# A change to a kernel

A Trainium2 kernel in raw Bass. Each change is traced through the code before it is run; then its result is given, and at the end why.

## The inputs

The reference program's inputs, by name, type and shape:

~~~text
x: float32 [3125, 256]
src: int32 [50000]
dst: int32 [50000]
edge_weight: float32 [50000]
edge_weight_n2: float32 [50000]
L0_gnn_W1: float32 [4, 64, 256]
L0_gnn_a1: float32 [4, 128]
L0_gnn_W2: float32 [256, 256]
L0_gnn_a2: float32 [512]
L1_gnn_gamma: float32 [256]
L1_gnn_beta: float32 [256]
L1_gnn_W_in: float32 [256, 256]
L1_gnn_b_in: float32 [256]
L1_gnn_W_out: float32 [256, 256]
L1_gnn_b_out: float32 [256]
L1_gnn_W_x2i: float32 [512, 512]
L1_gnn_b_x2i: float32 [512]
L1_gnn_W_h2h: float32 [256, 512]
~~~

## The kernel

This version passes the check below. Parts that the changes do not touch are left out, as marked.

~~~python
import concourse.bass as bass
from concourse import mybir
from contextlib import ExitStack, contextmanager
F32, I32, BF16, U32 = mybir.dt.float32, mybir.dt.int32, mybir.dt.bfloat16, mybir.dt.uint32
ALU, ACT, AX = mybir.AluOpType, mybir.ActivationFunctionType, mybir.AxisListType
N, D, E = 3125, 256, 50000
HEADS, HID = 4, 64
TN = 125
NT = N // TN
CH = 128
SH = 14
EC = 392
EP = EC * CH
IQ, IP = 4, 104
NI = IQ * IP
G = 8
NG = NI // G
RB = 16
RING = 8
# ... lines 20 to 24 left out
assert NI >= EC + NT - 1 and EC % (2 * SH) == 0 and EP >= E
class Chain:
    def __init__(self, eng, sem):
        self.eng, self.sem, self.done, self.here, self.turn, self.per = eng, sem, 0, 0, None, 0
    def step(self, ins):
        ins.then_inc(self.sem, 1)
        self.here += 1
    def wait(self, back=0):
        n = self.done + self.here - back
        self.eng.wait_ge(self.sem, n if self.turn is None else self.turn * self.per + n)
    def __call__(self, ins):
        self.step(ins)
        self.wait()
    @contextmanager
    def loop(self, turns, per):
        self.done, self.here = self.done + self.here, 0
        with self.eng.Fori(0, turns) as i:
            self.turn, self.per = i, per
            yield i
            assert self.here == per, (self.here, per)
        self.turn, self.done, self.here = None, self.done + turns * per, 0
# ... lines 46 to 49 left out
def turns_of(eng, turns, chain=None, per=0):
    if chain is None:
        with eng.Fori(0, turns) as i:
            yield i
    else:
        with chain.loop(turns, per) as i:
            yield i
def alternate(eng, count, step, chain=None, per=0):
    with turns_of(eng, count // 2, chain, 2 * per) as i:
        step(i * 2, 0, i)
        step(i * 2 + 1, 1, i)
    if count % 2:
        step(count - 1, 0, count // 2)
def skewed(eng, count, ahead, behind, chain=None, per=0):
    ahead(0, 0, 0)
    pairs = (count - 1) // 2
    with turns_of(eng, pairs, chain, 2 * per) as i:
        ahead(i * 2 + 1, 1, i)
        behind(i * 2, 0, i)
        ahead(i * 2 + 2, 0, i + 1)
        behind(i * 2 + 1, 1, i)
    n = 2 * pairs
    if count - 1 > n:
        ahead(n + 1, 1, pairs)
        behind(n, 0, pairs)
        behind(n + 1, 1, pairs)
    else:
        behind(n, 0, pairs)
def build(nc, x, src, dst, edge_weight, edge_weight_n2, W1, a1, W2, a2, gamma, beta,
          W_in, b_in, W_out, b_out, W_x2i, b_x2i, W_h2h, out):
    ctx = ExitStack()
    with ctx:
        held = []
        def sem(name):
            held.append(nc.alloc_semaphore(name=name))
            return held[-1]
        def end_stage():
            with nc.Block() as block:
                @block.gpsimd
                def _(pool):
# ... lines 90 to 99 left out
        def sb(name, shape, dt=F32, scope=ctx):
            return scope.enter_context(nc.sbuf_tensor(name, shape, dt))
# ... lines 102 to 106 left out
        row_local = dram("row_local", (NI * CH,), BF16)
        row_other = dram("row_other", (NI * CH,), BF16)
# ... lines 109 to 112 left out
        bank = [ctx.enter_context(nc.psum_tensor(f"bank{i}", [128, 512], F32)) for i in range(8)]
        part = sb("part", [128, 1])
        col = sb("col", [128, 128])
# ... lines 116 to 123 left out
        acc = sb("acc", [TN, NT * (D + HEADS)])
        w_aug = [sb(f"w_aug{i}", [128, KD, D + 2 * HEADS]) for i in range(2)]
        cnt_s = sb("cnt_s", [128, NT])
        cnt_d = sb("cnt_d", [128, NT])
        place_i = sb("place_i", [128, EC], I32)
        rec_s = sb("rec_s", [128, EC, 4])
        stage_p = sb("stage_p", [128, 2, SH], I32)
        stage_r = sb("stage_r", [128, 2, SH, 4])
        disorder = sb("disorder", [1, 1], I32)
        def item_arrays(name):
            return {"local": sb(name + "_local", [128, NI]), "index": sb(name + "_index", [128, NI], I32),
                    "weight": sb(name + "_weight", [128, NI]), "tiles": sb(name + "_tiles", [1, NI], I32)}
        it_s, it_d = item_arrays("src"), item_arrays("dst")
        high = sb("high", [128, NI])
        same_f = sb("same_f", [IP, IQ * CH])
        same_b = sb("same_b", [IP, IQ * CH])
        link = sb("link", [IP, 4])
# ... lines 141 to 147 stand in the diff
        spread = sb("spread", [TN, NT])
        w_all = sb("w_all", [128, NI * HEADS])
        def scatter(name, pool, rec, to, first, last, ready=None):
            s_stage, s_turn = sem(name + "_stage"), sem(name + "_turn")
            s_free = [sem(name + f"_free{h}") for h in range(2)]
            flat = rec[:].rearrange("p j f -> p (j f)")
            def half(g, r, h, first_use):
                if not first_use:
                    pool.wait_ge(s_free[h], r * (16 * SH))
                at = (g * 2 + h) * SH
                nc.gpsimd.tensor_copy(stage_p[:, h, :], place_i[:, bass.ds(at, SH)]).then_inc(s_stage, 1)
                nc.gpsimd.tensor_copy(stage_r[:, h, :, :].rearrange("p a f -> p (a f)"),
                                      flat[:, bass.ds(at * 4, SH * 4)]).then_inc(s_stage, 1)
                pool.wait_ge(s_stage, r * 4 + (2 * h + 2))
                pool.sem_inc(s_turn, 1)
                for k in range(SH):
                    nc.gpsimd.indirect_dma_start(to, bass.IndirectOffsetOnAxis(ap=stage_p[:, h, k:k + 1], axis=0),
# ... lines 165 to 167 left out
            with pool.Fori(1, last - first) as r:
                for h in range(2):
                    half(r + first, r, h, False)
            for h in range(2):
                pool.wait_ge(s_free[h], (last - first) * 16 * SH)
        def sort_digit(c, rec, digit, low):
            v = nc.vector
            c(v.tensor_scalar(digit[:], rec[:, :, 0], 1.0 / TN, -0.496, ALU.mult, ALU.add))
            c(v.tensor_scalar(digit[:], digit[:], ROUND, ROUND, ALU.add, ALU.subtract))
            c(v.tensor_scalar(digit[:], digit[:], float(NT - 1), None, ALU.min))
# ... lines 178 to 192 stand in the diff
                c(v.tensor_copy(cnt[:, 0:buckets], bank[0][:, 128:128 + buckets]))
                c(v.tensor_tensor_scan(incl[:, 0:buckets], cnt[:, 0:buckets], cnt[:, 0:buckets], 0.0, ALU.add, ALU.bypass))
                c(v.tensor_tensor(off[:, 0:buckets], incl[:, 0:buckets], cnt[:, 0:buckets], ALU.subtract))
                c(v.scalar_tensor_tensor(off[:, 0:buckets], off[:, 0:buckets], -1.0, bank[0][:, 0:buckets], ALU.add, ALU.add))
                c(v.memset(place[:], 0.0))
                def mark(b, i):
                    c.step(v.tensor_scalar(equal[:, i, :], digit[:], col[:, bass.ds(b, 1)], None, ALU.is_equal))
                def count(b, i):
                    c.step(v.tensor_tensor_scan(run[:, i, :], equal[:, i, :], equal[:, i, :], off[:, bass.ds(b, 1)], ALU.add, ALU.bypass))
                def take(i):
                    c.step(v.copy_predicated(place[:], equal[:, i, :].bitcast(U32), run[:, i, :]))
                with c.loop(buckets // 2, 6) as i:
                    mark(i * 2, 0)
                    c.wait(1)
                    mark(i * 2 + 1, 1)
                    c.wait(1)
                    count(i * 2, 0)
                    c.wait(1)
                    count(i * 2 + 1, 1)
                    c.wait(1)
                    dve.sem_inc(s_turn, 1)
                    take(0)
                    c.wait(0)
                    dve.sem_inc(s_turn, 1)
                    take(1)
                c.wait()
                mark(buckets - 1, 0)
                c.wait()
                count(buckets - 1, 0)
                c.wait()
                take(0)
                c.wait()
                c(v.tensor_copy(place_i[:], place[:]))
            def tensor(pe, buckets):
                pe.wait_ge(s_tot, 1)
                nc.tensor.matmul(bank[0][:, 0:buckets], below[:], tot[:, 0:buckets], start=True, stop=True)
                nc.tensor.matmul(bank[0][:, 128:128 + buckets], ones[:], tot[:, 0:buckets], start=True, stop=True)
                pe.drain().then_inc(s_sum, 1)
            return vector, tensor
        with ExitStack() as scope:
            rec_d = sb("rec_d", [128, EC, 4], F32, scope)
            src_i = sb("src_i", [128, EC], I32, scope)
            dst_i = sb("dst_i", [128, EC], I32, scope)
            next_i = sb("next_i", [128, EC], I32, scope)
# ... lines 237 to 243 stand in the diff
            falls = sb("falls", [128, 1], F32, scope)
            falls1 = sb("falls1", [1, 1], F32, scope)
            w_nat = [sb(f"w_nat{i}", [128, KD, D], F32, scope) for i in range(2)]
            a_blk = [sb(f"a_blk{i}", [128, KD, 2 * HEADS], F32, scope) for i in range(2)]
            tmp = (digit, equal, run, place, tot, cnt, incl, off)
            s_iota, s_const, s_x, s_pad, s_in, s_c = (sem(k) for k in ("iota", "const", "in_x", "pad", "in_edges", "order_c"))
            s_w, s_rd, s_recd, s_fl, s_fm, s_wt = (sem(k) for k in ("in_w", "rec_d_out", "rec_d_made", "falls_v", "falls_m", "w_trans"))
            rank_v, rank_t = rank("rank", tmp)
            with nc.Block() as block:
                @block.sync
                def _(sp):
                    full = E // EC
                    rest = E - full * EC
                    sp.wait_ge(s_pad, 1)
                    loads = 0
                    for t, a, shift in ((src_i, src, 0), (dst_i, dst, 0), (wgt_s, edge_weight_n2, 0), (wgt_d, edge_weight, 0),
                                        (next_i, dst, 1)):
                        sp.dma_start(t[0:full, :], a[shift:shift + full * EC].rearrange("(p j) -> p j", j=EC)).then_inc(s_in, 16)
                        sp.dma_start(t[full:full + 1, 0:rest - shift],
                                     a[shift + full * EC:E].rearrange("(o j) -> o j", o=1)).then_inc(s_in, 16)
                    sp.dma_start(x_sb[:], x.rearrange("(t p) d -> p t d", p=TN)).then_inc(s_x, 16)
                    with nc.allow_non_contiguous_dma(reason="a few hundred words"):
                        for i, (W, a, heads) in enumerate(((W1.rearrange("h o i -> (h o) i"), a1, HEADS),
# ... lines 267 to 269 left out
                            hid = D // heads
                            for half in range(2):
                                for h in range(heads):
                                    for k in range(KD):
                                        lo, hi = max(h * hid, k * 128), min((h + 1) * hid, (k + 1) * 128)
                                        if lo < hi:
                                            sp.dma_start(a_blk[i][lo - k * 128:hi - k * 128, k, half * heads + h:half * heads + h + 1],
# ... lines 277 to 285 left out
                def _(pool):
                    for t, pattern, per in ((part, [[0, 1]], 1), (col, [[1, 128]], 0), (item_no, [[1, IQ]], IQ)):
# ... lines 288 to 290 left out
                def _(dve):
# ... lines 292 to 306 left out
                    c(v.tensor_scalar(ident[:], col[:], part[:], None, ALU.is_equal))
                    c(v.tensor_scalar(below[:], col[:], part[:], None, ALU.is_gt))
                    v.drain().then_inc(s_const, 1)
                    dve.wait_ge(s_in, 160)
                    for rec, key, other, weight in ((rec_s, src_i, dst_i, wgt_s), (rec_d, dst_i, src_i, wgt_d)):
                        c.step(v.tensor_copy(rec[:, :, 0], key[:]))
                        c.step(v.tensor_copy(rec[:, :, 1], other[:]))
                        c.step(v.tensor_copy(rec[:, :, 2], weight[:]))
                    c.wait()
                    v.drain().then_inc(s_recd, 1)
                    c(v.tensor_tensor(equal[:, 0, :], dst_i[:], next_i[:], ALU.is_gt))
# ... lines 318 to 326 stand in the diff
                    c(v.tensor_copy(cnt_d[:], bank[1][:, 128:128 + NT]))
                    c(v.tensor_scalar(falls1[:], bank[1][0:1, 0:1], 1.0, None, ALU.min))
                    c(v.tensor_copy(disorder[:], falls1[:]))
                    rank_v(dve, c, rec_s, False, NT)
                    c(v.tensor_copy(cnt_s[:], cnt[:, 0:NT]))
                @block.tensor
                def _(pe):
                    pe.wait_ge(s_fl, 1)
                    nc.tensor.matmul(bank[1][:, 0:1], ones[:], falls[:], start=True, stop=True).then_inc(s_fm, 1)
                    pe.wait_ge(s_fl, 2)
                    nc.tensor.matmul(bank[1][:, 128:128 + NT], ones[:], tot[:, 0:NT], start=True, stop=True).then_inc(s_fm, 1)
                    rank_t(pe, NT)
                    pe.wait_ge(s_wt, 1)
                    for i, heads in enumerate((HEADS, 1)):
                        for k in range(KD):
                            for m in range(KD):
                                nc.tensor.transpose(bank[2 + 3 * i + k][:, m * 128:(m + 1) * 128], w_nat[i][:, m, k * 128:(k + 1) * 128], ident[:])
                        for k in range(KD):
                            for m in range(KD):
                                nc.tensor.matmul(bank[4 + 3 * i][:, k * 2 * heads:(k + 1) * 2 * heads], w_nat[i][:, m, k * 128:(k + 1) * 128],
                                                 a_blk[i][:, m, 0:2 * heads], start=(m == 0), stop=(m == KD - 1))
                    pe.drain().then_inc(s_wt, 1)
                @block.scalar
                def _(act):
                    act.wait_ge(s_wt, 2)
                    for i, heads in enumerate((HEADS, 1)):
                        for k in range(KD):
                            nc.scalar.activation(w_aug[i][:, k, 0:D], bank[2 + 3 * i + k][:, 0:D], ACT.Copy)
                            nc.scalar.activation(w_aug[i][:, k, D:D + 2 * heads], bank[4 + 3 * i][:, k * 2 * heads:(k + 1) * 2 * heads], ACT.Copy)
            end_stage()
            rec_u = rec_d
            place_keep = sb("place_keep", [128, EC], I32, scope)
            s_c, s_pl, s_sc, s_re = (sem(k) for k in ("sort_c", "sort_places", "sort_scattered", "sort_reload"))
            passes = [rank(f"rank{i}", tmp) for i in range(2)]
            with nc.Block() as block:
# ... lines 362 to 381 left out
                def _(pool):
                    flag = pool.value_load(disorder[0:1, 0:1], min_val=0, max_val=1)
                    with pool.If(flag != 0):
                        for i in range(2):
                            pool.wait_ge(s_pl, i + 1)
                            scatter(f"sort{i}", pool, rec_u, rec_dst if i else rec_half, 0, EC // (2 * SH))
# ... lines 388 to 396 left out
        def items(block, scope, name, which, recs, counts, it, attention):
# ... lines 398 to 405 left out
            rows = sb(name + "_rows", [IP, IQ, CH * 4], F32, scope)
            loc = sb(name + "_loc", [IP, IQ, CH], F32, scope)
            oth = sb(name + "_oth", [IP, IQ, CH], F32, scope)
            wg = sb(name + "_wg", [IP, IQ, CH], F32, scope)
            hi = sb(name + "_hi", [IP, IQ, CH], F32, scope)
            lo = sb(name + "_lo", [IP, IQ, CH], F32, scope)
            loc_b = sb(name + "_loc_b", [IP, IQ, CH], BF16, scope)
            lo_b = sb(name + "_lo_b", [IP, IQ, CH], BF16, scope)
            prev = sb(name + "_prev", [IP, 2], F32, scope)
            whole = sb(name + "_whole", [IP, 2], F32, scope)
            s_c, s_j, s_rows, s_t, s_tl, s_rw, s_tr, s_ed, s_b = (sem(name + k) for k in (
                "_c", "_j", "_rows", "_t", "_tl", "_rw", "_tr", "_ed", "_b"))
# ... lines 418 to 420 left out
            def _(dve):
# ... lines 422 to 478 left out
                for b, to in ((0, it["local"]), (1, it["index"]), (2, it["weight"]), (3, high)):
                    if b == 3 and not attention:
                        continue
                    v.tensor_copy(to[:].rearrange("e (p q) -> e q p", q=IQ),
                                  bank[b][:, 0:NI].rearrange("e (q p) -> e q p", q=IQ))
            @block.gpsimd
            def _(pool):
                pool.wait_ge(s_j, 1)
                for q in range(IQ):
                    nc.gpsimd.indirect_dma_start(rows[:, q, :], None, recs.rearrange("(c s) f -> c (s f)", s=CH),
                                                 bass.IndirectOffsetOnAxis(ap=jcol_i[:, q:q + 1], axis=0)).then_inc(s_rows, 16)
            @block.sync
            def _(sp):
# ... lines 492 to 494 left out
                sp.dma_start(it["tiles"][:], tile_tab[which].rearrange("(o n) -> o n", o=1)).then_inc(s_tl, 16)
                if attention:
# ... lines 497 to 500 left out
                    for i, q, s in ((0, IQ - 1, CH - 1), (1, 0, 0)):
# ... lines 502 to 508 left out
            def _(pe):
                pe.wait_ge(s_rw, 1)
                for b, t in enumerate((loc, oth, wg, hi)):
                    for q in range(IQ):
                        nc.tensor.transpose(bank[b][:, q * IP:(q + 1) * IP], t[:, q, :], ident[0:IP, 0:IP])
                pe.drain().then_inc(s_tr, 1)
        def row_stats(block, name):
# ... lines 516 to 518 left out
            def _(dve):
                c = Chain(dve, s_c)
                v = nc.vector
                with dve.Fori(0, NT) as t:
                    v.bn_stats(stats[:, bass.ds(t * 6, 6)], x_flat[:, bass.ds(t * D, D)])
# ... lines 524 to 526 left out
                c(v.tensor_tensor(spread[:], st[:, :, 1], st[:, :, 4], ALU.subtract))
# ... lines 528 to 537 left out
        def project(block, scope, name, srcs, weights, bias, width, func, finish, store, prepare=None, act_ahead=None):
            K = KD * srcs
# ... lines 540 to 544 left out
            nb = (K + 3) // 4
            flow = Flow(hbuf=hbuf, res=res, s_tr=s_tr, s_h=s_h, s_zc=s_zc, s_w=s_w)
            def product(b):
                return bank[4 + b][0:TN, 0:width]
# ... lines 549 to 553 left out
            def _(pe):
                pe.sem_inc(s_tr, 2)
                pe.sem_inc(s_z, 2)
                def ahead(n, b, r):
                    pe.wait_ge(s_h, n + 3)
                    pe.wait_ge(s_ht, n + 1)
                    for k in range(K):
                        last = nc.tensor.transpose(bank[2 * b + k // 4][:, (k % 4) * TN:(k % 4 + 1) * TN],
                                                   hbuf[:, b, k * 128:(k + 1) * 128], ident[0:TN, 0:TN])
                    last.then_inc(s_tr, 1)
                def behind(n, b, r):
                    pe.wait_ge(s_ht, n + 3)
                    pe.wait_ge(s_zc, n + 1)
                    for k in range(K):
                        last = nc.tensor.matmul(product(b), h_t[:, b, k, :], weights[:, k, 0:width],
                                                start=(k == 0), stop=(k == K - 1 and bias is None))
                    if bias is not None:
                        last = nc.tensor.matmul(product(b), ones[0:1, 0:TN], bias[:], start=False, stop=True)
                    last.then_inc(s_z, 1)
                skewed(pe, NT, ahead, behind)
            @block.scalar
# ... lines 575 to 583 stand in the diff
                        m = min(4, K - 4 * k)
                        last = nc.scalar.activation(h_t[:, b, 4 * k:4 * k + m, :],
                                                    bank[2 * b + k][:, 0:m * TN].rearrange("p (k n) -> p k n", k=m), func)
                    last.then_inc(s_ht, 1)
                def behind(n, b, r):
                    act.wait_ge(s_z, n + 3)
                    act.wait_ge(s_w[b], r * 16 + 16)
                    finish(act, n, product(b), res[:, b, :]).then_inc(s_zc, 1)
                skewed(act, NT, ahead, behind)
# ... lines 593 to 599 left out
        def attention_finish(heads):
            def finish(act, n, product, res):
                nc.scalar.activation(res[:, 0:D], product[:, 0:D], ACT.Copy)
                nc.scalar.activation(s_tab[:, 0:heads * NT].rearrange("p (h t) -> p h t", h=heads)[:, :, bass.ds(n, 1)],
                                     product[:, D:D + heads].unsqueeze(2), ACT.Copy)
                return nc.scalar.activation(d_tab[:, bass.ds(n * heads, heads)], product[:, D + heads:D + 2 * heads], ACT.Copy)
            return finish
        def table_store(table):
            def store(sp, n, b, flow):
                sp.wait_ge(flow.s_zc, n + 3)
                sp.dma_start(table[bass.ds(n * TN, TN), :], flow.res[:, b, 0:D]).then_inc(flow.s_w[b], 16)
            return store
        def split_tables(block, name, heads):
            s_c = sem(name)
# ... lines 614 to 624 stand in the diff
            rows_l = sb(name + "_rows_l", [128, 2, G * CH], BF16, scope)
            rows_o = sb(name + "_rows_o", [128, 2, G * CH], BF16, scope)
            sel_l = sb(name + "_sel_l", [128, 2, G * CH], BF16, scope)
# ... lines 628 to 634 stand in the diff
            def rows_of(row, n):
                return row.rearrange("(o n) -> o n", o=1)[:, bass.ds(n * (G * CH), G * CH)].to_broadcast([128, G * CH])
            @block.sync
            def _(sp):
                sp.sem_inc(s_lo, 2)
                def step(n, b, r):
                    sp.wait_ge(s_lo, n + 1)
                    sp.dma_start(rows_l[:, b, :], rows_of(row_local, n)).then_inc(s_r[b], 16)
                    sp.dma_start(rows_o[:, b, :], rows_of(row_other, n)).then_inc(s_r[b], 16)
                alternate(sp, NG, step)
            @block.vector
            def _(dve):
                c = Chain(dve, s_c)
                v = nc.vector
                dve.sem_inc(s_sum, 2)
                def select(n, b, r):
                    dve.wait_ge(s_r[b], r * 32 + 32)
                    dve.wait_ge(s_l, n + 1)
                    v.tensor_scalar(sel_l[:, b, :], rows_l[:, b, :], part[:], None, ALU.is_equal)
                    v.tensor_scalar(sel_o[:, b, :], rows_o[:, b, :], part[:], None, ALU.is_equal).then_inc(s_lo, 1)
                    c.step(v.tensor_tensor(hot[:, b], high[:, bass.ds(n * G, G)].unsqueeze(2).to_broadcast([128, G, NT]),
# ... lines 656 to 671 stand in the diff
            def _(pe):
                pe.sem_inc(s_l, 2)
                def step(n, b, r):
                    _, tiles = nc.values_load_multi_w_load_instructions(
                        it_d["tiles"][0:1, bass.ds(n * G, G)], engines=[mybir.EngineType.PE], min_val=0, max_val=NT - 1,
                        skip_runtime_bounds_check_because="the items' tiles are sums of at most NT marks, less one")
                    pe.wait_ge(s_lo, n + 3)
                    pe.wait_ge(s_sum, n + 1)
                    for k in range(G):
                        o = bank[b * 2 + k // hg][:, (k % hg) * H * NT:(k % hg + 1) * H * NT]
                        for m in range(3):
# ... lines 683 to 691 stand in the diff
            L = IQ * CH
            e_t = sb(name + "_e_t", [IP, H, L], F32, scope)
            fwd = sb(name + "_fwd", [IP, H, L], F32, scope)
            bwd = sb(name + "_bwd", [IP, H, L], F32, scope)
            res = sb(name + "_res", [IP, H, L], F32, scope)
            ends = sb(name + "_ends", [IP, 4, H], F32, scope)
            c_row = sb(name + "_c_row", [H, 4, IP], F32, scope)
            c_run = sb(name + "_c_run", [H, 2, IP], F32, scope)
            c_in = sb(name + "_c_in", [H, 2, IP], F32, scope)
            c_col = sb(name + "_c_col", [IP, 2, H], F32, scope)
            s_1, s_2, s_3, s_4, s_5, s_6, s_7, s_8 = (sem(name + f"_s{i}") for i in range(8))
            def scan(c, o, e, same, forward):
                r = res[:].rearrange("p h l -> p (h l)")
                c(nc.vector.tensor_copy(res[:], same[:].unsqueeze(1).to_broadcast([IP, H, L])))
# ... lines 706 to 710 left out
            def _(pe):
                for h in range(H):
                    for q in range(IQ):
                        nc.tensor.transpose(bank[h][0:IP, q * CH:(q + 1) * CH],
                                            e_all[:, h, :].rearrange("e (p q) -> e q p", q=IQ)[:, q, :], ident[:])
                pe.drain().then_inc(s_1, 1)
                pe.wait_ge(s_3, 1)
                for k in range(4):
                    nc.tensor.transpose(bank[4][0:H, k * IP:(k + 1) * IP], ends[:, k, :], ident[0:IP, 0:IP])
                pe.drain().then_inc(s_4, 1)
                pe.wait_ge(s_5, 1)
                for k in range(2):
                    nc.tensor.transpose(bank[5][0:IP, k * H:(k + 1) * H], c_in[:, k, :], ident[0:H, 0:H])
                pe.drain().then_inc(s_6, 1)
                pe.wait_ge(s_7, 1)
                for h in range(H):
                    for q in range(IQ):
                        nc.tensor.transpose(bank[h][:, q * IP:(q + 1) * IP], fwd[:, h, q * CH:(q + 1) * CH], ident[0:IP, 0:IP])
                pe.drain().then_inc(s_8, 1)
            @block.scalar
            def _(act):
                act.wait_ge(s_1, 1)
                for h in range(H):
                    nc.scalar.activation(e_t[:, h, :], bank[h][0:IP, :], ACT.Copy)
                act.drain().then_inc(s_2, 1)
            @block.vector
            def _(dve):
# ... lines 738 to 744 left out
                c(v.tensor_copy(ends[:, 2:4, :], link[:, 2:4].unsqueeze(2).to_broadcast([IP, 2, H])))
                dve.drain().then_inc(s_3, 1)
                dve.wait_ge(s_4, 1)
                c(v.tensor_copy(c_row[:], bank[4][0:H, 0:4 * IP].rearrange("h (k p) -> h k p", k=4)))
# ... lines 749 to 755 left out
                for k, at in ((0, 0), (1, L - 1)):
                    c(v.tensor_scalar(c_col[:, k, :], bank[5][0:IP, k * H:(k + 1) * H], link[:, k:k + 1], None, ALU.add))
# ... lines 758 to 763 left out
                for h in range(H):
                    c(v.tensor_tensor(e_all[:, h, :].rearrange("e (p q) -> e q p", q=IQ),
                                      e_all[:, h, :].rearrange("e (p q) -> e q p", q=IQ),
                                      bank[h][:, 0:NI].rearrange("e (q p) -> e q p", q=IQ), ALU.subtract))
            fence(block, name + "_f2")
            @block.scalar
            def _(act):
                nc.scalar.activation(w_all[:, 0:NI * H].rearrange("e (n h) -> e h n", h=H), e_all[:], ACT.Exp)
        def aggregate(name, table, it, W, into, weight=None, heads=1):
# ... lines 773 to 776 left out
            UN = IXB * G
            HH = heads // 2
            with ExitStack() as scope:
# ... lines 780 to 782 left out
                scaled = sb(name + "_scl", [128, RING, D], F32, scope) if heads > 1 else None
                with nc.Block() as block:
                    @block.gpsimd
                    def _(pool):
                        pool.wait_ge(s_z, 1)
                        def turn(i, begin=False):
                            for g in range(IXB):
                                pool.wait_ge(s_ix, i * IXB + (g + 1))
                                pool.sem_inc(s_turn, 1)
                                for k in range(g * G, (g + 1) * G):
# ... lines 793 to 800 left out
                                    nc.gpsimd.indirect_dma_start(rows[:, k % RB, 0:D], None, table,
                                                                 bass.IndirectOffsetOnAxis(ap=ix[:, k:k + 1], axis=0)).then_inc(s_g[k % RB], 16)
# ... lines 803 to 806 left out
                    def _(act):
                        def indices(i, g, begin=False):
                            if not begin:
                                act.wait_ge(s_mm, (i - 1) * UN + ((g + 1) * G + RING))
                            nc.scalar.activation(ix[:, g * G:(g + 1) * G], it["index"][:, bass.ds((i * IXB + g) * G, G)], ACT.Copy).then_inc(s_ix, 1)
                        def scale(n, k, r):
                            act.wait_ge(s_g[k], r * 16 + 16)
                            act.wait_ge(s_mm, n + 1)
                            for h in range(HH):
                                last = nc.scalar.activation(scaled[:, k % RING, h * HID:(h + 1) * HID], rows[:, k, h * HID:(h + 1) * HID],
                                                            ACT.Copy, scale=w_all[:, bass.ds(n * HEADS + h, 1)])
                            last.then_inc(s_half, 1)
# ... lines 819 to 838 left out
                    def _(dve):
# ... lines 840 to 845 left out
                        def make(n, k, r):
                            dve.wait_ge(s_mm, n + 1)
                            o = sel[:, k % RING, :]
                            if heads == 1:
                                nc.vector.tensor_scalar(o, col[:, 0:TN], it["local"][:, bass.ds(n, 1)],
                                                        weight[:, bass.ds(n, 1)], ALU.is_equal, ALU.mult).then_inc(s_sel, 1)
                            else:
                                nc.vector.tensor_scalar(o, col[:, 0:TN], it["local"][:, bass.ds(n, 1)],
                                                        None, ALU.is_equal).then_inc(s_sel, 1)
                                dve.wait_ge(s_g[k], r * 16 + 16)
                                wv = w_all[:, bass.ds(n * HEADS + HH, HEADS - HH)]
                                nc.vector.tensor_tensor(scaled[:, k % RING, HH * HID:].rearrange("e (h o) -> e h o", o=HID),
                                                        rows[:, k, HH * HID:D].rearrange("e (h o) -> e h o", o=HID),
                                                        wv.unsqueeze(2).to_broadcast([128, HEADS - HH, HID]), ALU.mult).then_inc(s_use, 1)
                        def tiles_of(n):
                            return nc.values_load_multi_w_load_instructions(
                                it["tiles"][0:1, bass.ds(n, RB)], engines=[mybir.EngineType.DVE], min_val=0, max_val=NT - 1,
                                skip_runtime_bounds_check_because="the items' tiles are sums of at most NT marks, less one")[1]
                        def add(n, k, t):
                            dve.wait_ge(s_mm, n + (1 + RING))
                            dve.wait_ge(s_add, n + RING)
                            o = into[:, bass.ds(t * W, W)]
                            nc.vector.tensor_tensor(o, o, bank[k % RING][0:TN, 0:W], ALU.add).then_inc(s_add, 1)
# ... lines 869 to 871 left out
                        with dve.Fori(0, turns - 1) as i:
                            tiles = tiles_of(i * RB)
                            for k in range(RB):
                                make(i * RB + (k + LEAD), (k + LEAD) % RB, i + (k + LEAD) // RB)
                                add(i * RB + k, k, tiles[k])
                        at = (turns - 1) * RB
                        tiles = tiles_of(at)
                        for k in range(RB):
                            if k + LEAD < RB:
                                make(at + k + LEAD, k + LEAD, turns - 1)
                            add(at + k, k, tiles[k])
                    @block.tensor
                    def _(pe):
                        with pe.Fori(0, NI // RB) as i:
                            for k in range(RB):
                                n = i * RB + k
                                o = bank[k % RING][0:TN, :]
                                pe.wait_ge(s_sel, n + 1)
                                pe.wait_ge(s_add, n + 1)
                                if heads == 1:
                                    pe.wait_ge(s_g[k], i * 16 + 16)
                                    nc.tensor.matmul(o[:, 0:W], sel[:, k % RING, :], rows[:, k, 0:W], start=True, stop=True).then_inc(s_mm, 1)
                                else:
                                    nc.tensor.matmul(o[:, D:W], sel[:, k % RING, :], w_all[:, bass.ds(n * HEADS, HEADS)], start=True, stop=True)
# ... lines 896 to 899 left out
        ROUNDS = EC // (2 * SH)
        part1, part2 = 8, 11
        def prep_norm(dve, c, flow):
            def step(n, b, r):
                dve.wait_ge(flow.s_tr, n + 1)
                nc.vector.tensor_scalar(flow.hbuf[:, b, :], x_flat[:, bass.ds(n * D, D)], mean[:, bass.ds(n, 1)], rstd[:, bass.ds(n, 1)],
                                        ALU.subtract, ALU.mult).then_inc(flow.s_h, 1)
            alternate(dve, NT, step)
        with ExitStack() as scope:
            with nc.Block() as block:
# ... lines 910 to 917 left out
                with ExitStack() as inner:
                    project(block, inner, "pr1", 1, w_aug[0], None, D + 2 * HEADS, ACT.Relu, attention_finish(HEADS),
                            table_store(z_tab), prepare=prep_norm)
                fence(block, "f3")
                split_tables(block, "sp1", HEADS)
                fence(block, "f4")
                with ExitStack() as inner:
                    edge_softmax(block, inner, "es1", HEADS)
            end_stage()
        W = D + HEADS
        aggregate("ag1", z_tab, it_d, W, acc[:], heads=HEADS)
        with ExitStack() as scope:
            inv = sb("inv", [TN, NT, HEADS], F32, scope)
            up = sb("up", [TN, 2, D], F32, scope)
# ... lines 932 to 934 left out
            def prep_elu(dve, c, flow):
                v = nc.vector
                c(v.tensor_scalar(inv[:], acc[:].rearrange("p (t w) -> p t w", w=W)[:, :, D:W], 1e-30, None, ALU.max))
                c(v.reciprocal(inv[:], inv[:]))
                def ahead(n, b, r):
                    dve.wait_ge(flow.s_h, n + 1)
                    c(v.tensor_tensor(up[:, b, :].rearrange("p (h o) -> p h o", h=HEADS),
                                      acc[:, bass.ds(n * W, D)].rearrange("p (h o) -> p h o", h=HEADS),
                                      inv[:].rearrange("p t h -> p (t h)")[:, bass.ds(n * HEADS, HEADS)].unsqueeze(2).to_broadcast([TN, HEADS, HID]), ALU.mult))
                    v.tensor_scalar(neg[:, b, :], up[:, b, :], 0.0, None, ALU.min).then_inc(s_mn, 1)
                    c.step(v.tensor_scalar(up[:, b, :], up[:, b, :], 0.0, -1.0, ALU.max, ALU.add))
                def behind(n, b, r):
                    dve.wait_ge(flow.s_tr, n + 1)
                    dve.wait_ge(s_ex, n + 1)
                    c.wait(2)
# ... lines 950 to 955 stand in the diff
                @block.gpsimd
                def _(pool):
                    scatter("sc2", pool, rec_s, rec_src, part1, part2)
                with ExitStack() as inner:
                    project(block, inner, "pr2", 1, w_aug[1], None, D + 2, ACT.Copy, attention_finish(1), table_store(z2_tab),
                            prepare=prep_elu, act_ahead=exp_step)
                fence(block, "f5")
                split_tables(block, "sp2", 1)
# ... lines 964 to 979 left out
        with nc.Block() as block:
# ... lines 981 to 1006 left out
            def _(dve):
# ... lines 1008 to 1013 left out
                c(v.tensor_tensor(hb[:], x_sb[:], wide(mean[:]), ALU.subtract))
# ... lines 1015 to 1018 left out
                c(v.tensor_scalar(vec[:, 2, :], bank[0][0:TN, 0:D], 1.0 / N, None, ALU.mult))
                c(v.tensor_tensor(hb[:], hb[:], tall(2), ALU.subtract))
# ... lines 1021 to 1023 left out
                c(v.tensor_scalar(vec[:, 3, :], bank[1][0:TN, 0:D], 1.0 / N, None, ALU.mult))
# ... lines 1025 to 1036 left out
            def _(pe):
                for i, (t, s) in enumerate(((hb[:], s_p), (sq, s_p2))):
                    pe.wait_ge(s_v, i + 1)
                    for k in range(NT):
                        last = nc.tensor.matmul(bank[i][0:TN, 0:D], ones[0:TN, 0:TN], t[:, k, :], start=(k == 0), stop=(k == NT - 1))
                    last.then_inc(s, 1)
            fence(block, "f7")
            def prep_copy(dve, c, flow):
                def step(n, b, r):
                    dve.wait_ge(flow.s_tr, n + 1)
                    nc.vector.tensor_copy(flow.hbuf[:, b, :], hb_flat[:, bass.ds(n * D, D)]).then_inc(flow.s_h, 1)
# ... lines 1048 to 1051 left out
            def io_store(sp, n, b, flow):
                sp.wait_ge(flow.s_zc, n + 3)
                sp.dma_start(fout_tab[bass.ds(n * TN, TN), :], flow.res[:, b, D:2 * D]).then_inc(s_w2, 16)
                sp.wait_ge(s_w2, n * 16 + 16)
                sp.dma_start(fin_tab[bass.ds(n * TN, TN), :], flow.res[:, b, 0:D]).then_inc(flow.s_w[b], 16)
# ... lines 1057 to 1065 left out
        with ExitStack() as scope:
            outb = sb("outb", [TN, 2, D], F32, scope)
            s_go = sem("gru_out")
            def prep_gru(dve, c, flow):
                v = nc.vector
                def ahead(n, b, r):
                    dve.wait_ge(flow.s_tr, n + 1)
                    for i, s in enumerate((acc[:, 0:NT * D], a_out[:], hb_flat)):
                        last = v.tensor_copy(flow.hbuf[:, b, i * D:(i + 1) * D], s[:, bass.ds(n * D, D)])
                    last.then_inc(flow.s_h, 1)
                def behind(n, b, r):
                    dve.wait_ge(flow.s_zc, n + 3)
                    dve.wait_ge(flow.s_w[b], r * 16 + 16)
                    o, gate, new = outb[:, b, :], flow.res[:, b, 0:D], flow.res[:, b, D:2 * D]
                    c(v.tensor_tensor(o, hb_flat[:, bass.ds(n * D, D)], new, ALU.subtract))
                    c(v.tensor_tensor(o, o, gate, ALU.mult))
                    c(v.tensor_tensor(o, o, new, ALU.add))
                    v.tensor_tensor(o, o, x_flat[:, bass.ds(n * D, D)], ALU.add).then_inc(s_go, 1)
# ... lines 1084 to 1087 left out
            def out_store(sp, n, b, flow):
                sp.wait_ge(s_go, n + 1)
                sp.dma_start(out[bass.ds(n * TN, TN), :], outb[:, b, :]).then_inc(flow.s_w[b], 16)
# ... lines 1091 to 1110 left out
~~~

## The check

Each version is built for the chip and then run in the instruction-level simulator with its race detector on. The run must end, and the outputs must be finite and agree with the reference within bounds. A version can fail by a data race, a semaphore race, a deadlock, NaN or inf, wrong values, a read of memory that it has not written, or a refusal by the build. The simulator fills memory that was never written with NaN and refuses most reads of bytes that still belong to an earlier tile.

## Change 1, to the kernel above

~~~diff
--- before.py
+++ after.py
@@ -141,7 +141,7 @@
         s_tab = sb("s_tab", [TN, HEADS * NT])
         d_tab = sb("d_tab", [TN, NT * HEADS])
         s_part = sb("s_part", [TN, 3, HEADS * NT], BF16)
-        d_part = sb("d_part", [TN, 3, NT * HEADS], BF16)
+        d_part = sb("d_part", [TN, NT * 3 * HEADS], BF16)
         stats = sb("stats", [TN, NT * 6])
         mean = sb("mean", [TN, NT])
         rstd = sb("rstd", [TN, NT])
@@ -178,15 +178,21 @@
             if low:
                 c(v.scalar_tensor_tensor(digit[:], digit[:], -float(TN), rec[:, :, 0], ALU.mult, ALU.add))
                 c(v.tensor_scalar(digit[:], digit[:], float(TN - 1), None, ALU.min))
+        def count_all(c, digit, equal, tot, buckets):
+            with c.loop(buckets // 5, 5) as i:
+                for k in range(5):
+                    c.wait(1)
+                    b = i * 5 + k
+                    c.step(nc.vector.tensor_scalar(equal[:, k % 2 if k < 4 else 2, :], digit[:], col[:, bass.ds(b, 1)], 0.0,
+                                                   ALU.is_equal, ALU.add, accum_out=tot[:, bass.ds(b, 1)]))
+            c.wait()
         def rank(name, tmp):
             digit, equal, run, place, tot, cnt, incl, off = tmp
             s_tot, s_sum, s_turn = sem(name + "_tot"), sem(name + "_sum"), sem(name + "_turn")
             def vector(dve, c, rec, low, buckets):
                 v = nc.vector
                 sort_digit(c, rec, digit, low)
-                with c.loop(buckets, 1) as b:
-                    c(v.tensor_scalar(equal[:, 0, :], digit[:], col[:, bass.ds(b, 1)], 0.0, ALU.is_equal, ALU.add,
-                                             accum_out=tot[:, bass.ds(b, 1)]))
+                count_all(c, digit, equal, tot, buckets)
                 c.wait()
                 dve.drain().then_inc(s_tot, 1)
                 dve.wait_ge(s_sum, 1)
@@ -237,7 +243,7 @@
             wgt_s = sb("wgt_s", [128, EC], F32, scope)
             wgt_d = sb("wgt_d", [128, EC], F32, scope)
             digit = sb("digit", [128, EC], F32, scope)
-            equal = sb("equal", [128, 2, EC], F32, scope)
+            equal = sb("equal", [128, 3, EC], F32, scope)
             run = sb("run", [128, 2, EC], F32, scope)
             place = sb("place", [128, EC], F32, scope)
             tot, cnt, incl, off = (sb(k, [128, 128], F32, scope) for k in ("tot", "cnt", "incl", "off"))
@@ -318,9 +324,7 @@
                     c(v.tensor_reduce(falls[:], equal[:, 0, :], AX.X, ALU.add))
                     v.drain().then_inc(s_fl, 1)
                     sort_digit(c, rec_d, digit, False)
-                    with c.loop(NT, 1) as b:
-                        c(v.tensor_scalar(equal[:, 0, :], digit[:], col[:, bass.ds(b, 1)], 0.0, ALU.is_equal, ALU.add,
-                                                 accum_out=tot[:, bass.ds(b, 1)]))
+                    count_all(c, digit, equal, tot, NT)
                     c.wait()
                     v.drain().then_inc(s_fl, 1)
                     dve.wait_ge(s_fm, 2)
@@ -575,9 +579,11 @@
             def _(act):
                 act.sem_inc(s_ht, 2)
                 act.sem_inc(s_zc, 2)
+                if act_ahead is not None:
+                    act_ahead(act, 0, 0)
                 def ahead(n, b, r):
                     if act_ahead is not None:
-                        act_ahead(act, n, b)
+                        act_ahead(act, n + 1, 1 - b)
                     act.wait_ge(s_tr, n + 3)
                     act.wait_ge(s_z, n + 1)
                     for k in range(nb):
@@ -614,11 +620,13 @@
             @block.vector
             def _(dve):
                 c = Chain(dve, s_c)
-                for tab, parts in ((s_tab, s_part), (d_tab, d_part)):
-                    for k in range(3):
-                        c(nc.vector.tensor_copy(parts[:, k, 0:heads * NT], tab[:, 0:heads * NT]))
+                d4 = d_part[:, 0:NT * 3 * heads].rearrange("p (t m h) -> p m t h", m=3, h=heads)
+                for k in range(3):
+                    for t, o in ((s_tab[:, 0:heads * NT], s_part[:, k, 0:heads * NT]),
+                                 (d_tab[:, 0:heads * NT].rearrange("p (t h) -> p t h", h=heads), d4[:, k])):
+                        c(nc.vector.tensor_copy(o, t))
                         if k < 2:
-                            c(nc.vector.tensor_tensor(tab[:, 0:heads * NT], tab[:, 0:heads * NT], parts[:, k, 0:heads * NT], ALU.subtract))
+                            c(nc.vector.tensor_tensor(t, t, o, ALU.subtract))
         def edge_softmax(block, scope, name, H):
             s_lo, s_l, s_sum, s_c = (sem(name + k) for k in ("_sel", "_look", "_sum", "_c"))
             s_r = [sem(name + f"_row{b}") for b in range(2)]
@@ -628,7 +636,8 @@
             sel_o = sb(name + "_sel_o", [128, 2, G * CH], BF16, scope)
             hot = sb(name + "_hot", [128, 2, G, NT], F32, scope)
             prod = sb(name + "_prod", [128, G, H, NT], F32, scope)
-            es = sb(name + "_es", [128, G, H], F32, scope)
+            es = sb(name + "_es", [128, 2, G, H], F32, scope)
+            ed = sb(name + "_ed", [128, 2, G, H], F32, scope)
             e_all = sb(name + "_e", [128, H, NI], F32, scope)
             hg = G // 2 if H > 1 else G
             nb = G // hg
@@ -656,16 +665,18 @@
                                              col[:, 0:NT].unsqueeze(1).to_broadcast([128, G, NT]), ALU.is_equal))
                 def sums(n, b, r):
                     dve.wait_ge(s_l, n + 3)
+                    dve.wait_ge(s_sum, n + 1)
                     c.wait(1)
                     for k in range(nb):
                         c.step(v.tensor_tensor(prod[:, k * hg:(k + 1) * hg],
                                                  bank[b * 2 + k][:, 0:hg * H * NT].rearrange("e (g h t) -> e g h t", g=hg, h=H),
                                                  hot[:, b, k * hg:(k + 1) * hg].unsqueeze(2).to_broadcast([128, hg, H, NT]), ALU.mult))
-                    c.wait()
-                    c(v.tensor_reduce(es[:], prod[:], AX.X, ALU.add))
-                    v.tensor_tensor(e_all[:, :, bass.ds(n * G, G)], es[:].rearrange("e g h -> e h g"),
-                                    bank[4 + b][:, 0:G * H].rearrange("e (g h) -> e h g", h=H), ALU.add).then_inc(s_sum, 1)
-                skewed(dve, NG, select, sums, c, 2 + nb)
+                    c.step(v.tensor_reduce(ed[:, b], bank[4 + b][:, 0:G * 3 * H].rearrange("e (g m h) -> e g h m", m=3, h=H), AX.X, ALU.add))
+                    c.wait(1)
+                    c(v.tensor_reduce(es[:, b], prod[:], AX.X, ALU.add))
+                    v.tensor_tensor(e_all[:, :, bass.ds(n * G, G)], es[:, b].rearrange("e g h -> e h g"),
+                                    ed[:, b].rearrange("e g h -> e h g"), ALU.add).then_inc(s_sum, 1)
+                skewed(dve, NG, select, sums, c, 3 + nb)
                 c(dve.drain())
                 c(v.scalar_tensor_tensor(e_all[:], e_all[:], 0.01, e_all[:], ALU.mult, ALU.max))
             @block.tensor
@@ -683,9 +694,8 @@
                             nc.tensor.matmul(o, sel_o[0:TN, b, k * CH:(k + 1) * CH], s_part[:, m, 0:H * NT],
                                              start=(m == 0), stop=(m == 2))
                     for k in range(G):
-                        for m in range(3):
-                            last = nc.tensor.matmul(bank[4 + b][:, k * H:(k + 1) * H], sel_l[0:TN, b, k * CH:(k + 1) * CH],
-                                                    d_part[:, m, bass.ds(tiles[k] * H, H)], start=(m == 0), stop=(m == 2))
+                        last = nc.tensor.matmul(bank[4 + b][:, k * 3 * H:(k + 1) * 3 * H], sel_l[0:TN, b, k * CH:(k + 1) * CH],
+                                                d_part[:, bass.ds(tiles[k] * (3 * H), 3 * H)], start=True, stop=True)
                     last.then_inc(s_l, 1)
                 alternate(pe, NG, step)
             fence(block, name + "_f1")
@@ -950,6 +960,8 @@
                     v.tensor_tensor(flow.hbuf[:, b, :], up[:, b, :], ex[:, b, :], ALU.add).then_inc(flow.s_h, 1)
                 skewed(dve, NT, ahead, behind, c, 2)
             def exp_step(act, n, b):
+                if isinstance(n, int) and n >= NT:
+                    return
                 act.wait_ge(s_mn, n + 1)
                 nc.scalar.activation(ex[:, b, :], neg[:, b, :], ACT.Exp).then_inc(s_ex, 1)
             with nc.Block() as block:
~~~

### Trace

1. Hunks in order.
- `d_part`: `[TN, 3, NT*HEADS]` becomes `[TN, NT*3*HEADS]`, 300 bf16 either way.
- `count_all`: five counts a turn, rotating `equal` slots 0,1,0,1,2, accumulating into `tot` columns, on the chain semaphore. It replaces the one-count loops in `rank` and in the dst count.
- `equal`: 2 to 3 slots, 1568 bytes more per partition.
- `project`, ScalarE: `act_ahead(act, 0, 0)` up front, then `act_ahead(act, n + 1, 1 - b)` in `ahead`. Touches `s_mn`, `s_ex`, `ex`, `neg`.
- `split_tables`: `d_part` is filled in (t, m, h) order.
- `edge_softmax`: `es` doubled, `ed` added, a wait on `s_sum`, a reduce over bank 4+b, per 3+nb; TensorE issues one 3H-column matmul per item.
- `exp_step`: returns early for an `int` n >= NT.

2. `count_all` slots. Before step k, `c.wait(1)` leaves only the newest step open. Turn 0: k=2 rewrites slot 0 after two steps, and the wait requires the first of them done. k=3 rewrites slot 1, with step 1 done. k=4 takes slot 2. In turn 1, k=0 rewrites slot 0, last used by k=2 of turn 0, three steps back. k=4 rewrites slot 2, five back. `tot` columns are distinct. The `c.wait()` after the loop asks for everything.

3. `count_all` counts. 25 buckets give 5 turns. A low digit is clipped to TN-1, so 125 buckets would give 25 turns; the call is left out. Five steps equal `per`. The first wait is `done - 1`, with `done` positive after `sort_digit`. `tot` is reused for the src count only after `dve.wait_ge(s_fm, 2)`, so the earlier matmul has read it. No fault here.

4. `split_tables`. With heads=4, `d4[:, k]` addresses column t*12 + k*4 + h. TensorE reads `bass.ds(tiles[k] * 12, 12)`: three parts of four heads for one tile, ending at 24*12+12 = 300, in bounds. With heads=1 the region is 75 columns, tile stride 3. Each copy and subtract is a `c(...)`, so `t - o` sees the finished part. Every read column is written.

5. Bank 4+b. One item's output is 12 columns, G=8 gives 96 fp32, inside one bank. Each group is one matmul with `start=True`; the Trainium skill's PSUM page says this clears bits and not data, so neighbours keep their values. The view `e g h m` has three free dims and reduces over m, with an fp32 result. One PSUM tensor input, legal for VectorE.

6. `sums` ordering. `s_sum` is primed to 2. At n=0 the new wait asks 1, at n=2 it asks 3, i.e. sums 0 finished, before `es[:, 0]` and `ed[:, 0]` are rewritten. `c.wait(1)` after the `ed` step leaves only `ed` open, so `prod` is complete; `c(reduce es)` then waits for all, `ed` included, before the final add. `prod` is rewritten only after the previous reduce was waited for. Does TensorE overwrite bank 4+b too early? It waits `s_sum >= n+1`, raised by the add that follows the waited reduce.

7. `sums` step count: select 1, products nb, `ed` 1, `es` 1, so 3+nb, and the loop assertion holds. At n=51 in the tail every earlier step has been waited for, so `hot` is ready.

8. ScalarE early exp, opening trips of pr2. Order: exp 0, then `ahead(0)` with exp 1, which needs `s_mn >= 2`. VectorE runs ahead 0, then ahead 1, before behind 0. Ahead 1 waits `s_h >= 2`. TensorE's `wait_ge(s_h, n + 3)` for tile 0 implies a start value of 2 (the priming line is left out). So exp 1 can start. Does exp n+1 overwrite an `ex` half still read? VectorE ahead n+1 waits `s_h >= n+2`, i.e. behind n-1 finished, and exp n+1 waits for that ahead through `s_mn`. The half is free.

9. Middle trip, i=5. `ahead(11)` calls exp 12, needing `s_mn >= 13`, from VectorE ahead 12, which follows behind 10. Behind 10 needs `s_ex >= 11`, already given, and `s_tr >= 11`, that is transpose 8 with the priming of 2. No cycle.

10. Last trip. `skewed(act, NT, ...)` with NT=25: `pairs = 24 // 2 = 12`, n=24, and `count - 1 > n` is false, so the tail is only `behind(24)`. Tile 24 therefore gets its ahead inside the hardware loop, as `ahead(i * 2 + 2, 0, i + 1)` at i=11. It calls `exp_step(act, i*2+3, 1)`. Does the guard stop it? `isinstance(n, int) and n >= NT` is tested once, while the body is emitted, and there n is an expression of the loop register, not an `int`. The guard is false and the wait and the activation are emitted for every turn.

11. At i=11 that instruction is `wait_ge(s_mn, 26)`. The printed increment of `s_mn` is one per VectorE `ahead`, on the `min` into `neg`. That skew covers tiles 0..24, giving 25. Could a priming line left out supply one more? Exp 0 waits `s_mn >= 1` precisely for `neg` of tile 0; with a primed count it would run before that write. The protocol `n + 1` with one increment per tile shows a start at 0. So 26 is never reached.

12. Consequence. ScalarE stops before `wait_ge(s_tr, 27)` of tile 24, so `h_t` for tile 24 is not written, TensorE's behind 24 stays on `s_ht >= 27`, and `table_store` never gets its last `s_zc`. The block cannot end. pr1 passes no `act_ahead`, so it is not affected.

13. Ranking. The counting, split and softmax edits close. The pr2 wait for a 26th `s_mn` is certain on every schedule, and nothing printed fails earlier. The forecast is a hang in pr2, near the last tile.

Verdict before the run: it deadlocks (chance of passing: 4 in 100).

### Result

The version failed with a data race.

~~~text
RaceCondition: Single-core race (core 0)
READ(up) without proper synchronization with prior op WRITE(up) which is DVE instruction #2070, but this READ is only synchronized with DVE instructions through #2069.
Prior Instruction I-4904 : DVE TensorScalarPtr out=[dt.float32@up_set:[[512, 125], [1, 256]]] in=[dt.float32@up_set:[[512, 125], [1, 256]], 0, -1] op0=AluOpType.max reverse0=False op1=AluOpType.add reverse1=False apply_transpose=False is_tensor_scalar_addr=False is_scalar_tensor_tensor=False is_tensor_tensor_scan=False negate_second_output=False  update:S[pr2_c]++1
Current Instruction I-4916 : DVE TensorTensor wait:S[pr2_c]>=50 out=[dt.float32@pr2_hbuf_set:[[512, 125], [1, 256]]] in=[dt.float32@up_set:[[512, 125], [1, 256]], dt.float32@ex_set:[[512, 125], [1, 256]]] op=AluOpType.add  update:S[pr2_h]++1
~~~

## Trying a fix

The final `behind(24)` adds `up` and `ex` after `pr2_c` >= 50. The chain has 2 steps for `inv` and 2 for each of 25 tiles, 52 in all; `c.wait(2)` asks 50, and the max/add into `up` of tile 24, DVE #2070, is the 52nd. In the loop two steps of the next tile follow; in the tail none do. Formerly exp 24 followed ScalarE's `s_tr` wait of tile 23, hence transpose 23 and add 23, which follows #2070. `act_ahead(act, n + 1, 1 - b)` puts exp 24 before that wait, so `s_ex` covers only the `min`, #2069. The tail must wait for the whole chain. The same line also emits exp 25, whose `s_mn` >= 26 nobody supplies (steps 10, 11); a drained increment after add 24 frees it safely.

~~~diff
--- before.py
+++ after.py
@@ -957,7 +957,8 @@
                     dve.wait_ge(flow.s_tr, n + 1)
                     dve.wait_ge(s_ex, n + 1)
-                    c.wait(2)
+                    c.wait(0 if c.turn is None else 2)
                     v.tensor_tensor(flow.hbuf[:, b, :], up[:, b, :], ex[:, b, :], ALU.add).then_inc(flow.s_h, 1)
                 skewed(dve, NT, ahead, behind, c, 2)
+                dve.drain().then_inc(s_mn, 1)
             def exp_step(act, n, b):
                 if isinstance(n, int) and n >= NT:
~~~

The tail now waits for 52, so the last `up` write is complete; loop waits keep their two-step allowance. The drain raises `s_mn` to 26 after add 24, so the surplus exp reads written `neg` and overwrites an `ex` half no longer read. Add 24 needs only exp 24 and transpose 22, so no cycle forms. `s_ex` ends at 26, after its last wait. The main risk is a further fault in the later, unseen stages. Chance of passing: 86 in 100.

The patched version passed the check.

The run confirms that the two edits together pass; neither was tested alone, and the patched version was not run on a chip. They cure the race and supply the 26th `s_mn`. The early exp stays, but a surplus exp 25 takes the exp of tile 23's `neg` again, and the guard in `exp_step` still never fires at NT = 25; it could go. That transpose 23 comes after add 23 rests on `s_h` being primed to 2, on a left-out line.

## Why change 1 failed

The deciding rule comes from the kernel's `Chain`: an "all but k" wait covers an operand only if at least k younger steps follow the one that wrote it, and at the last `behind` there are none. Before the change, the order came from outside the chain, through `act.wait_ge(s_tr, n + 3)` in front of the exp.

On a chip this pair is likely harmless. The Trainium skill's VectorE page measures stale same-engine reads without a semaphore but says one intervening VectorE op removes them, and `behind(23)` intervenes. This exact pair was not run on a chip.

The trace in hindsight. Step 13 is false where it says "nothing printed fails earlier" and where it forecasts a hang as the result. No step counted `c.wait(2)` in `behind(24)`. Step 8 followed `s_mn` only for the opening trips and the reuse of `ex`, and did not ask what else the old position of the exp had ordered.

The hang of steps 10 to 12 follows from the code, but no run showed it. VectorE does not need the 26th count and reaches `behind(24)` once `s_ex` is 25, so the race is reported first.

To carry over. When an instruction on one engine is moved ahead of a wait, list what its semaphore used to prove to the other engines through that wait. In a skewed loop, recount any "all but k" wait at the last `behind`, where no `ahead` follows.
